# A change to a kernel

A Trainium2 kernel in raw Bass. Each change is traced through the code before it is run; then its result is given, and at the end why.

## The inputs

The reference program's inputs, by name, type and shape:

~~~text
L0_attn_x: float32 [2, 1024, 128]
L0_attn_Wq: float32 [128, 128]
L0_attn_bq: float32 [128]
L0_attn_Wk: float32 [128, 128]
L0_attn_bk: float32 [128]
L0_attn_Wv: float32 [128, 128]
L0_attn_bv: float32 [128]
L0_attn_Wo: float32 [128, 128]
L0_attn_bo: float32 [128]
L0_ffn_ln1_w: float32 [128]
L0_ffn_ln1_b: float32 [128]
L0_ffn_ln2_w: float32 [128]
L0_ffn_ln2_b: float32 [128]
L0_ffn_smha_sim: float32 [128, 8]
L0_ffn_smha_gates: float32 [8]
L0_ffn_q_proj: float32 [8, 128, 128]
L0_ffn_k_proj: float32 [8, 128, 128]
L0_ffn_v_proj: float32 [8, 128, 128]
L0_ffn_o_proj: float32 [8, 128, 128]
L0_ffn_moe_sim: float32 [128, 8]
L0_ffn_moe_gates: float32 [8]
L0_ffn_w1: float32 [8, 128, 128]
L0_ffn_w2: float32 [8, 128, 128]
~~~

## The kernel

This version passes the check below. Parts that the changes do not touch are left out, as marked.

~~~python
from contextlib import ExitStack
import concourse.bass as bass
from concourse import mybir
ALU = mybir.AluOpType
ACT = mybir.ActivationFunctionType
AX = mybir.AxisListType
F32 = mybir.dt.float32
F32R = mybir.dt.float32r
BF16 = mybir.dt.bfloat16
P = 128
EPS = 1e-5
MASKED = -3.0e38
def preln_layer(nc, x, Wq, bq, Wk, bk, Wv, bv, Wo, bo, ln1_w, ln1_b, ln2_w, ln2_b,
                smha_sim, smha_gates, q_proj, k_proj, v_proj, o_proj, moe_sim, moe_gates, w1, w2, out):
    NB, S, C = x.shape
    NH = 16
    D = C // NH
    NE = q_proj.shape[0]
    NT = S // P
    HALF = 512
    NHF = S // HALF
    TPH = HALF // P
    PT = NB * TPH
    assert C == P and NB == 2 and NE * C == 1024 and NT == 8
    GH = 4
    NG = NH // GH
# ... lines 27 to 47 stand in the diff
            return stack.enter_context(nc.sbuf_tensor(name, shape, dt))
        def sem(name):
            return ctx.enter_context(nc.semaphore(name))
        ps = ctx.enter_context(nc.psum_tensor("ps", [P, 8, 512], F32))
        psf = ps[:, :, :].rearrange("p a b -> p (a b)")
        ident = tensor("ident", [P, P], F32)
        identb = tensor("identb", [P, P], BF16)
        maskb = tensor("maskb", [P, P], BF16)
        spread = tensor("spread", [P, NE, P], BF16)
        before = tensor("before", [P, NE, NE], BF16)
        ones = tensor("ones", [P, P], F32)
# ... lines 59 to 61 left out
        bcol = tensor("bcol", [P, 4], F32)
        lncol = tensor("lncol", [P, 4], F32)
        bv_row = tensor("bv_row", [P, P], F32)
        bo_row = tensor("bo_row", [P, P], F32)
        gates = tensor("gates", [P, 2, NE], F32)
        sims = tensor("sims", [P, 4, NE], F32)
        simsq = tensor("simsq", [P, 2 * NE], F32)
        simn2 = tensor("simn2", [P, 2 * NE], F32)
        simrn = tensor("simrn", [P, 2 * NE], F32)
        wnat = tensor("wnat", [P, 4, P], F32)
        wT = tensor("wT", [P, 4, P], F32)
        X = tensor("X", [P, NB * NT, P], F32)
        U = tensor("U", [P, NB * NT, P], F32)
        nT = tensor("nT", [P, NB * S], F32)
# ... lines 76 to 78 left out
        powout = tensor("powout", [P, NB, 2, NT], F32)
        tmp8 = tensor("tmp8", [P, 4, NT], F32)
        sumq = tensor("sumq", [P, NB * NHF], F32)
        sumx = tensor("sumx", [P, NB], F32)
        cvec = tensor("cvec", [P, NB], F32)
        cvecb = tensor("cvecb", [P, NB, P], F32)
        row_add = tensor("row_add", [P, NB, P], F32)
        whi = tensor("whi", [P, NW, NE * C], F32R)
        wlo = tensor("wlo", [P, NW, NE * C], F32R)
        HT = tensor("HT", [P, NB * S], F32)
        wraw = tensor("wraw", [P, 2, NE * C], F32)
        SQ = wraw[:, 0, :]
        RP = tensor("RP", [P, NHF, PT, 3 * NE], BF16)
        RPT = tensor("RPT", [P, NHF, S], BF16)
        rw = tensor("rw", [P, NHF, PT, NE], F32)
        gt = tensor("gt", [P, NHF, 3, PT, NE], F32)
        cmp_ = wraw[:, 1, :].bitcast(BF16)[:, 0:2 * PT * NE * NE].rearrange("p (t i j e) -> p t i j e", t=2, i=PT, j=NE)
        g1 = tensor("g1", [P, 6, PT], F32)
# ... lines 97 to 103 stand in the diff
        vst = tensor("vst", [P, 2, NT, GH, 32], F32, early)
        tanhs = tensor("tanhs", [P, 4, 2, HALF], F32, early)
        hout = tensor("hout", [P, 2, HALF], F32, early)
        early.close()
        HS = tensor("HS", [P, NB * NT, P], F32)
        sring = tensor("sring", [P, 3, HALF], F32)
        shi = tensor("shi", [P, 3, HALF], F32R)
        slo = tensor("slo", [P, 3, HALF], F32R)
        qT = tensor("qT", [P, NB * NHF, HALF], F32)
        kT = tensor("kT", [P, NB * NHF, HALF], F32)
        vT = tensor("vT", [P, 2, HALF], F32)
        V = tensor("V", [P, NB * NT, P], F32)
        prob = tensor("prob", [P, 2, S], F32)
# ... lines 117 to 119 left out
        rwn = tensor("rwn", [P, NHF, PT, NE], F32)
        ahi = tensor("ahi", [P, NB * S], F32R)
        alo = tensor("alo", [P, NB * S], F32R)
        gel = tensor("gel", [P, 2, HALF], F32)
# ... lines 124 to 128 left out
        s_small = sem("small_loaded")
        s_const = sem("consts_made")
        s_id = sem("ident_made")
        s_pool = sem("pool_step")
        s_dve = sem("dve_step")
        s_powin = sem("pow_inputs")
        s_pow = sem("pow_results")
        s_xn = sem("xn_ready")
        s_job = sem("job_products")
# ... lines 138 to 148 stand in the diff
        s_tanh = sem("tanh_done")
        s_pair = sem("tanh_pairs_used")
        s_head = sem("heads_emptied")
        s_ht = [sem(f"heads_moved{u}") for u in range(2)]
        s_wraw = [sem(f"wraw_loaded{u}") for u in range(2)]
        s_wsplit = sem("weights_split")
        s_o1 = sem("out_proj_ready")
# ... lines 156 to 165 left out
        s_rpT = sem("rw_partsT")
        s_rpt = sem("rpt_ready")
        s_bc = sem("bcast_ready")
        s_s = sem("scaled_ready")
        s_shi = sem("scaled_hi")
        s_slo = sem("scaled_lo")
        s_mm = sem("steps_done")
# ... lines 173 to 178 stand in the diff
        s_rows = sem("logit_rows_ready")
        s_rowsc = sem("logit_rows_copied")
        s_rwn = sem("gates_over_rowsum")
        s_op2 = sem("oproj_second_ready")
        s_esc = sem("experts_scaled")
        s_pool2 = sem("pool_sums")
        s_qk = sem("qk_copied")
# ... lines 186 to 204 left out
        s_moe = sem("moe_copied")
        s_mtr = sem("moe_turned")
        s_fin = sem("fin_ready")
        s_out = [sem(f"out_stored{u}") for u in range(2)]
        SCORES = 3 + NHF * NG * NT * 2
        NS = NB * NHF * NE
        LAG = 3
# ... lines 212 to 218 stand in the diff
                  logits=10, exp=10, ranks=11, weights=12, rw=13, rpt=14)
        ring_jobs = []
        for m in range(NB * NHF):
            for e in range(NE):
                ring_jobs.append(("bc", m, e))
                if e == 3 and m:
                    ring_jobs.append(("v", m - 1, 0))
        RING = {j: n for n, j in enumerate(ring_jobs)}
# ... lines 227 to 229 left out
        LOGITS_T = (((7, 7), (5, 6)), ((0, 1), (5, 6)))
        LOGITS = ((7, 7), (2, 7))
        RW_TURNED = (7, 7, 2, 7)
        def op_bank(T, k):
            if T < PT:
# ... lines 235 to 238 left out
        def place(T):
            m = T // TPH
            return m % NB, m // NB * TPH + T % TPH
        def tile_of(b, i):
            return (i // TPH * NB + b) * TPH + i % TPH
        def score_bank(T):
            if T < PT:
# ... lines 246 to 252 left out
        def pt_until(T):
            return sum(1 for j in ptjobs if j[0] <= T)
        GR = 4 * NE
        def rows_of(c):
            return U[0:2 * GR, c * PT:(c + 1) * PT, :].rearrange("p i c -> p (i c)")
        def toks(c, b):
            return slice(c * S + b * HALF, c * S + (b + 1) * HALF)
        block = ctx.enter_context(nc.Block())
        @block.sync
        def _(sp):
            xv = x.rearrange("b (i p) c -> b p i c", p=P)
            for c in range(NHF):
                for b in range(NB):
                    m = c * NB + b
                    sp.dma_start(X[:, m * TPH:(m + 1) * TPH, :], xv[b, :, c * TPH:(c + 1) * TPH]).then_inc(s_x[c], 16)
                if c == 0:
                    for n, w in enumerate((Wq, Wk, Wv, Wo)):
                        sp.dma_start(wnat[:, n, :], w).then_inc(s_wnat, 16)
            def load_weight(n):
                if n >= 2:
                    sp.wait_ge(s_wsplit, n - 1)
                src = (q_proj, k_proj, v_proj, o_proj, w1, w2)[n]
                sp.dma_start(wraw[:, n % 2, :].rearrange("p (e n) -> p e n", e=NE),
# ... lines 276 to 306 stand in the diff
                sp.wait_ge(s_head, 2 + G + 1)
                half, g = divmod(G, NG)
                for j in range(GH):
                    for b in range(NB):
                        h = g * GH + j
                        sp.dma_start(HT[D * h:D * h + D, toks(half, b)],
                                     hout[32 * j + D * b:32 * j + D * b + D, G % 2, :]).then_inc(s_ht[G % 2], 16)
            ov = out.rearrange("b (i p) c -> b p i c", p=P)
            for m in range(NB * NHF):
                c, b = divmod(m, NB)
                sp.wait_ge(s_fin, m + 1)
                sp.dma_start(ov[b, :, c * TPH:(c + 1) * TPH, :],
                             fin[:, m * TPH:(m + 1) * TPH, :]).then_inc(s_out[m % 2], 16)
            for u in range(2):
                sp.wait_ge(s_out[u], 16 * NB * NHF // 2)
        @block.gpsimd
        def _(pool):
            pool.memset(ident[:, :], 0.0).then_inc(s_pool, 1)
            pool.memset(warm[:, :], 0.0).then_inc(s_const, 1)
# ... lines 326 to 329 left out
            pool.memset(ones[:, :], 1.0).then_inc(s_const, 1)
            pool.memset(start[:, 0:1], 0.0).then_inc(s_pair, 2)
            pool.memset(start[:, 1:2], 0.0).then_inc(s_head, 2)
            pool.memset(sims[:, 2:4, :], 0.0).then_inc(s_simz, 1)
# ... lines 334 to 337 left out
            pool.memset(identb[:, :], 0.0).then_inc(s_pool, 1)
            pool.memset(vst[:, 0, :, :, :], 0.0).then_inc(s_const, 1)
            pool.memset(vst[:, 1, :, :, :], 0.0).then_inc(s_const, 1)
            def power(n, o, i):
                pool.wait_ge(s_powin, n)
                pool.tensor_tensor(o, i, minus_half[:, 0:i.shape[1]], ALU.pow).then_inc(s_pow, 1)
            def flat(t, b):
# ... lines 345 to 350 stand in the diff
            pool.affine_select(out=maskb[:, :], in_=maskb[:, :], compare_op=ALU.is_ge, fill=MASKED,
                               base=0, pattern=[[-1, P]], channel_multiplier=1).then_inc(s_const, 1)
            pool.affine_select(out=before[:, :, :], in_=before[:, :, :], compare_op=ALU.is_gt, fill=0.0,
                               base=0, pattern=[[1, NE], [-1, NE]], channel_multiplier=0).then_inc(s_const, 1)
            for a in range(3):
                if a:
                    pool.wait_ge(s_pool, 6 + a)
                pool.affine_select(out=spread[:, :, :], in_=spread[:, :, :], compare_op=ALU.not_equal, fill=1.0,
                                   base=-NE * a, pattern=[[-1, NE], [0, P]], channel_multiplier=1)\
                    .then_inc(s_pool if a < 2 else s_const, 1)
            power(3, simrn[:, :], simn2[:, :])
            def residual(b):
                pool.wait_ge(s_y, b + 1)
                pool.wait_ge(s_o1, 4)
                for i in range(NT):
                    ins = pool.tensor_scalar(HS[:, b * NT + i, :], X[:, b * NT + i, :],
                                             powout[:, b, 0, i:i + 1], powin[:, b, 1, i:i + 1],
                                             ALU.mult, ALU.add)
                ins.then_inc(s_hs, 1)
            def direction(b, n):
                power(n, g1[:, 2 * b + 1, :], g1[:, 2 * b, :])
            def low(n):
# ... lines 373 to 375 left out
                pool.tensor_tensor(slo[:, n % 3, :], sring[:, n % 3, :], shi[:, n % 3, :].bitcast(F32),
                                   ALU.subtract).then_inc(s_slo, 1)
            def add_scaled(T):
                pool.wait_ge(s_esc, T + 1)
                t = eterm[:, T % 2]
                pool.tensor_tensor(t[:, 0:2, :], t[:, 0:2, :], t[:, 2:4, :], ALU.add).then_inc(s_pool2, 1)
                pool.wait_ge(s_pool2, 2 * T + 1)
                pool.tensor_tensor(t[:, 0, :], t[:, 0, :], t[:, 1, :], ALU.add).then_inc(s_pool2, 1)
                pool.wait_ge(s_pool2, 2 * T + 2)
                pool.wait_ge(s_acc, T + 1)
                pool.tensor_tensor(HS[:, T, :], HS[:, T, :], t[:, 0, :], ALU.add).then_inc(s_added, 1)
            def sum_residuals(b):
                pool.wait_ge(s_added, (b + 1) * NT)
                xb = X[:, b * NT:(b + 1) * NT, :]
                pool.tensor_tensor(xb, xb, HS[:, b * NT:(b + 1) * NT, :], ALU.add).then_inc(s_xh, 1)
            def n2_low(b):
                pool.wait_ge(s_n2hi, b + 1)
                sl = slice(b * S, (b + 1) * S)
                pool.tensor_tensor(alo[:, sl], nT[:, sl], ahi[:, sl].bitcast(F32), ALU.subtract).then_inc(s_n2lo, 1)
# ... lines 395 to 426 left out
        def _(act):
            act.dma_start(bcol[:, 0:1], bq.rearrange("(p a) -> p a", a=1)).then_inc(s_small, 16)
            act.dma_start(bcol[:, 1:2], bk.rearrange("(p a) -> p a", a=1)).then_inc(s_small, 16)
            act.dma_start(bcol[:, 2:3], bv.rearrange("(p a) -> p a", a=1)).then_inc(s_small, 16)
            for n, a in enumerate((ln1_w, ln1_b, ln2_w, ln2_b)):
                act.dma_start(lncol[:, n:n + 1], a.rearrange("(p a) -> p a", a=1)).then_inc(s_small, 16)
            for t, a in ((bv_row, bv), (bo_row, bo)):
                act.dma_start(t[:, :], a.rearrange("(a c) -> a c", a=1).to_broadcast([P, P])).then_inc(s_small, 16)
            for n, a in enumerate((smha_gates, moe_gates)):
                act.dma_start(gates[:, n, :], a.rearrange("(a c) -> a c", a=1).to_broadcast([P, NE]))\
                    .then_inc(s_small, 16)
            for n, a in enumerate((smha_sim, moe_sim)):
                act.dma_start(sims[:, n, :], a).then_inc(s_small, 16)
            act.wait_ge(s_const, 1)
            act.activation(warm[:, 1:2], warm[:, 0:1], ACT.Tanh).then_inc(s_tanh, 3)
            nq = 0
            for n, (what, b, h, e) in enumerate(JOBS):
                if e != "act":
                    continue
                act.wait_ge(s_job, n + 1)
                src = ps[:, n % 8, :]
                if what == "wT":
                    act.activation(wT[:, :, :].rearrange("p a b -> p (a b)"), src, ACT.Copy).then_inc(s_jact, 1)
                elif what == "xT":
                    act.activation(nT[:, toks(b, h)], src, ACT.Copy).then_inc(s_jact, 1)
                else:
# ... lines 453 to 456 left out
                    if nq == 0:
                        act.wait_ge(s_small, 16 * 13)
                    if nq >= 2:
                        act.wait_ge(s_rest, nq - 1)
                    if sign < 0 and c == 0:
                        act.wait_ge(s_sums, 1)
                    act.activation(q32[:, nq % 2, :], src, ACT.Identity, bias=bias, scale=sign)
                    act.activation(parts[:, t, 0, b, c * HALF:(c + 1) * HALF], src, ACT.Identity,
                                   bias=bias, scale=sign).then_inc(s_jact, 1)
# ... lines 466 to 491 left out
            def squares(part, b):
                act.wait_ge(s_nT, 2 * part + b)
                act.activation(SQ[:, 0:S], nT[:, b * S:(b + 1) * S], ACT.Square).then_inc(s_sq, 1)
            def n2_high(b):
                act.activation(ahi[:, b * S:(b + 1) * S], nT[:, b * S:(b + 1) * S], ACT.Copy).then_inc(s_n2hi, 1)
# ... lines 497 to 520 left out
            def attn_hi(q):
                act.wait_ge(s_av, 2 * q + 2)
                act.activation(ahi[:, q * HALF:(q + 1) * HALF], ps[:, HEADS, :], ACT.Copy).then_inc(s_ahi, 1)
# ... lines 524 to 546 left out
            def scale_experts(T):
# ... lines 548 to 552 left out
                for e in range(NE // 2):
                    ins = act.activation(eterm[:, T % 2, e, :], ps[:, op_bank(T, 1), e * P:(e + 1) * P], ACT.Copy,
                                         scale=rwn[:, b, i, NE // 2 + e:NE // 2 + e + 1])
                ins.then_inc(s_esc, 1)
# ... lines 557 to 582 left out
            for n in range(NS):
# ... lines 584 to 591 left out
                if n == MH["exp"]:
                    gate_exp(1, 1)
        @block.vector
        def _(dve):
            steps = [0]
            def link(ins):
                steps[0] += 1
                ins.then_inc(s_dve, 1)
                dve.wait_ge(s_dve, steps[0])
            def statistics(src, b):
                for i in range(NT):
                    last = dve.bn_stats(stats[:, b * NT + i, :], src[:, b * NT + i, :])
                link(last)
                for i in range(NT):
# ... lines 606 to 648 stand in the diff
                for b in range(NB):
                    n = JOB[("v", c, b)]
                    dve.wait_ge(s_job, n + 1)
                    for k in range(TPH):
                        last = dve.scalar_tensor_tensor(
                            out=VP[:, c * TPH + k, :, b * D:(b + 1) * D],
                            in0=ps[:, n % 8, k * P:(k + 1) * P].rearrange("p (h d) -> p h d", d=D),
                            scalar=0.5 if b == 0 else -0.5,
                            in1=cvecb[:, b, :].rearrange("p (h d) -> p h d", d=D), op0=ALU.mult, op1=ALU.add)
                    last.then_inc(s_jdve, 1)
            jd = emptied(JOB[("v", 1, 1)])[1]
            dve.wait_ge(s_jdve, jd)
            dve.wait_ge(s_const, 4)
            def stage_v(G):
                if G >= 2:
                    dve.wait_ge(s_pair, 2 + NT * (G - 1))
                g = G % NG
# ... lines 666 to 702 stand in the diff
                dve.tensor_tensor(wlo[:, n, :], wraw[:, n % 2, :], whi[:, n, :].bitcast(F32),
                                  ALU.subtract).then_inc(s_wsplit, 1)
            for n in range(NW):
                split_weight(n)
            def take_heads(G):
                if G >= 2:
                    dve.wait_ge(s_ht[G % 2], 16 * GH * NB * (G // 2))
                dve.wait_ge(s_pair, 2 + NT * (G + 1))
                dve.tensor_copy(hout[:, G % 2, :], ps[:, 6 + (G % 2 if G < NG else 0), :]).then_inc(s_head, 1)
                if G + 2 < NHF * NG:
                    stage_v(G + 2)
            def add_x1(c):
                for b in range(NB):
                    m = c * NB + b
                    dve.wait_ge(s_o1, m + 1)
                    xb = X[:, m * TPH:(m + 1) * TPH, :].rearrange("p a b -> p (a b)")
                    dve.tensor_tensor(xb, ps[:, OUT1[c][b], :], xb, ALU.add).then_inc(s_x1, 1)
            def x1_statistics(b):
                dve.wait_ge(s_x1, NB * (b + 1))
                m_, v_ = statistics(X, b)
                link(dve.tensor_scalar(powin[:, b, 0, :], v_, EPS, None, ALU.add))
                link(dve.reciprocal(tmp8[:, 0, :], powin[:, b, 0, :]))
                link(dve.tensor_tensor(tmp8[:, 1, :], tmp8[:, 0, :], v_, ALU.mult))
                dve.tensor_scalar(powin[:, b, 1, :], tmp8[:, 1, :], EPS, None, ALU.add).then_inc(s_powin, 1)
            def x1_norms(b):
                dve.wait_ge(s_pow, 4 + 2 * b)
                link(dve.tensor_tensor(tmp8[:, 2 + b, :], powout[:, b, 0, :], powout[:, b, 1, :], ALU.mult))
                dve.scalar_tensor_tensor(out=powin[:, b, 1, :], in0=mv[:, b * NT:(b + 1) * NT, 0], scalar=-1.0,
                                         in1=powout[:, b, 0, :], op0=ALU.mult, op1=ALU.mult).then_inc(s_y, 1)
                normalise(b, tmp8[:, 2 + b, :], s_u)
            def normed_early(b):
                dve.wait_ge(s_uT, b + 1)
                dve.tensor_scalar(nT[:, toks(0, b)], ps[:, 7, :], lncol[:, 0:1], lncol[:, 1:2],
                                  ALU.mult, ALU.add).then_inc(s_nTe, 1)
                dve.wait_ge(s_nTe, b + 1)
                sl = toks(0, b)
                dve.tensor_tensor(SQ[:, sl], nT[:, sl], nT[:, sl], ALU.mult).then_inc(s_sqe, 1)
# ... lines 740 to 747 left out
            def gate_norm(part, b):
                dve.wait_ge(s_log, 2 * part + b + 1)
                L = ps[:, LOGITS[part][b], :].rearrange("p (i e) -> p i e", e=2 * GR)
                dve.tensor_scalar(g1[:, 2 * b, :], L[:, :, GR], 1e-24, None, ALU.max).then_inc(s_powin, 1)
            def gate_logits(part, b, npow):
                lg, gr, ex = gt[:, b, 0, :, :], gt[:, b, 1, :, :], gt[:, b, 2, :, :]
                L = ps[:, LOGITS[part][b], :].rearrange("p (i e) -> p i e", e=2 * GR)[:, :, part * NE:(part + 1) * NE]
                dve.wait_ge(s_pow, npow)
                link(dve.tensor_tensor(lg, L, wide(g1[:, 2 * b + 1, :]), ALU.mult))
                link(dve.tensor_tensor(lg, lg, gates[:, part:part + 1, :].to_broadcast(full), ALU.subtract))
                link(dve.tensor_scalar(gr, lg, 0.0, None, ALU.max))
                link(dve.tensor_reduce(g1[:, 4, :], gr, AX.X, ALU.max))
                dve.tensor_tensor(ex, gr, wide(g1[:, 4, :]), ALU.subtract).then_inc(s_gex, 1)
                others = lg.unsqueeze(2).to_broadcast([P, NT, NE, NE])
                own = lg.unsqueeze(3).to_broadcast([P, NT, NE, NE])
                dve.tensor_tensor(cmp_[:, 0], others, own, ALU.is_gt)
                link(dve.tensor_tensor(cmp_[:, 1], others, own, ALU.is_equal))
            def gate_ranks(b):
                lg, gr, ss = gt[:, b, 0, :, :], gt[:, b, 1, :, :], g1[:, 5, :]
                link(dve.tensor_tensor(cmp_[:, 1], cmp_[:, 1],
                                       before[:, :, :].unsqueeze(1).to_broadcast([P, NT, NE, NE]), ALU.mult))
                link(dve.tensor_tensor(cmp_[:, 0], cmp_[:, 0], cmp_[:, 1], ALU.add))
                link(dve.tensor_reduce(lg, cmp_[:, 0], AX.X, ALU.add))
                link(dve.tensor_scalar(ss, g1[:, 4, :], 0.0, None, ALU.is_le))
                link(dve.scalar_tensor_tensor(out=lg, in0=lg, scalar=2.0, in1=wide(ss), op0=ALU.is_lt, op1=ALU.mult))
                link(dve.scalar_tensor_tensor(out=lg, in0=gr, scalar=0.0, in1=lg, op0=ALU.is_gt, op1=ALU.max))
            def gate_weights(part, b):
                lg, ex, ss = gt[:, b, 0, :, :], gt[:, b, 2, :, :], g1[:, 5, :]
                dve.wait_ge(s_gexo, 2 * part + b + 1)
                link(dve.tensor_tensor(ex, ex, lg, ALU.mult))
                link(dve.tensor_reduce(ss, ex, AX.X, ALU.add))
                link(dve.reciprocal(ss, ss))
                r = rw[:, b, :, :]
                link(dve.tensor_tensor(r, ex, wide(ss), ALU.mult))
                rp = RP[:, b, :, :]
                link(dve.tensor_copy(rp[:, :, 0:NE], r))
                link(dve.tensor_tensor(lg, r, rp[:, :, 0:NE], ALU.subtract))
                link(dve.tensor_copy(rp[:, :, NE:2 * NE], lg))
                dve.tensor_tensor(rp[:, :, 2 * NE:3 * NE], lg, rp[:, :, NE:2 * NE], ALU.subtract).then_inc(s_rp, 1)
            def rpt_copy(n, b):
                dve.wait_ge(s_rpT, n)
                dve.tensor_copy(RPT[0:3 * NE, b, :], ps[0:3 * NE, RW_TURNED[n - 1], :].bitcast(BF16))\
# ... lines 790 to 795 stand in the diff
            x1_norms(0)
            for b in range(NB):
                normed_early(b)
            take_heads(5)
            for b in range(NB):
                copy_rows(0, 0, b)
            gate_norm(0, 0)
# ... lines 803 to 809 left out
            def maxima(T):
# ... lines 811 to 813 left out
                link(dve.tensor_reduce(mx[:, 0, T:T + 1], psf[:, col:col + (i + 1) * P], AX.X, ALU.max))
                dve.tensor_scalar(mx[:, 1, T:T + 1], mx[:, 0, T:T + 1], -SMAX_SCALE, None,
                                  ALU.mult).then_inc(s_nb, 1)
            def attn_low(q):
                dve.wait_ge(s_ahi, q + 1)
                sl = slice(q * HALF, (q + 1) * HALF)
                dve.tensor_tensor(alo[:, sl], ps[:, HEADS, :], ahi[:, sl].bitcast(F32),
                                  ALU.subtract).then_inc(s_alo, 1)
# ... lines 822 to 826 left out
            for r, (kind, m, e) in enumerate(ring_jobs):
# ... lines 828 to 837 left out
                dve.tensor_tensor(sring[:, n % 3, :], ps[:, RING0 + r % 2, :], nT[:, toks(b, hf)],
                                  ALU.mult).then_inc(s_s, 1)
# ... lines 840 to 865 left out
            dve.tensor_copy(V[:, m * TPH:(m + 1) * TPH, :].rearrange("p a b -> p (a b)"), ps[:, 2, :]).then_inc(s_v, 1)
            def gates_over_rowsum(b):
                dve.wait_ge(s_exp, (b + 1) * NT)
                own = rowsum[:, b * NT:(b + 1) * NT]
                link(dve.reciprocal(own, own))
                dve.tensor_tensor(rwn[:, b], rw[:, b], own.unsqueeze(2).to_broadcast([P, NT, NE]),
                                  ALU.mult).then_inc(s_rwn, 1)
                dve.wait_ge(s_rwn, b + 1)
            def add_experts(T):
                dve.wait_ge(s_op, T + 2)
                for e in range(NE // 2):
                    for t in (T, T + 1):
# ... lines 878 to 880 left out
                        ins = dve.scalar_tensor_tensor(out=HS[:, t, :], in0=ps[:, op_bank(t, 0), e * P:(e + 1) * P],
                                                       scalar=rwn[:, b, i, e:e + 1], in1=HS[:, t, :],
                                                       op0=ALU.mult, op1=ALU.add)
                        if e < NE // 2 - 1:
                            ins.then_inc(s_dve, 1)
                            steps[0] += 1
                        else:
                            ins.then_inc(s_acc, 1)
            def second_statistics(b):
                dve.wait_ge(s_added, (b + 1) * NT)
                m_, v_ = statistics(HS, b)
                dve.tensor_scalar(powin[:, b, 0, :], v_, EPS, None, ALU.add).then_inc(s_powin, 1)
            def second_norm(b, npow):
                dve.wait_ge(s_pow, npow)
# ... lines 895 to 927 left out
            def moe_out(m):
                dve.wait_ge(s_mtr, m + 1)
                dve.wait_ge(s_xh, m // NHF + 1)
                dve.tensor_tensor(fin[:, m * TPH:(m + 1) * TPH, :].rearrange("p a b -> p (a b)"), ps[:, 7, :],
                                  X[:, m * TPH:(m + 1) * TPH, :].rearrange("p a b -> p (a b)"),
                                  ALU.add).then_inc(s_fin, 1)
            for n in range(NS):
# ... lines 935 to 939 left out
                dve.tensor_tensor(sring[:, (NS + n) % 3, :], ps[:, 2 + n % 2, :], gel[:, n % 2, :],
                                  ALU.mult).then_inc(s_s, 1)
# ... lines 942 to 960 left out
            moe_end(NB * NHF - 1)
            moe_out(NB * NHF - 1)
        @block.tensor
        def _(pe):
# ... lines 965 to 969 left out
            for n, (what, b, h, e) in enumerate(JOBS):
                if n >= 8:
                    eng, cnt = emptied(n - 8)
                    pe.wait_ge(s_jact if eng == "act" else s_jdve, cnt)
                bank = ps[:, n % 8, :]
                if what == "wT":
                    pe.wait_ge(s_wnat, 64)
# ... lines 977 to 1004 stand in the diff
            pe.wait_ge(s_jdve, sum(1 for j in JOBS if j[3] == "dve"))
            def scores(i, slot, kc, pair):
                for j in range(2):
                    h = 2 * pair + j
                    col = (i % 3) * 1024 + j * 512
                    last = pe.matmul(psf[:, col:col + 512], ops_k[:, slot, h, kc * P:(kc + 1) * P],
                                     ops_q[:, slot, h, :], start=True, stop=True)
                last.then_inc(s_score, 1)
            def heads(k, slot, bank):
                kc = k % NT
                for j in range(GH):
                    last = pe.matmul(ps[32 * j:32 * j + 32, bank, :], vst[:, slot, kc, j, :],
                                     tanhs[:, (2 * k + j // 2) % 4, j % 2, :], start=(kc == 0), stop=(kc == NT - 1))
                last.then_inc(s_pair, 1)
            with pe.Fori(0, NG // 2) as gg:
                def loop_heads(k):
                    u = k // NT
                    if k % NT == 0:
                        pe.wait_ge(s_head, 2 * gg + (u + 1))
                    pe.wait_ge(s_tanh, 32 * gg + (3 + 2 * k + 2))
                    heads(k, u, 6 + u)
# ... lines 1026 to 1032 stand in the diff
                        elif i >= 3:
                            pe.wait_ge(s_tanh, 32 * gg + (i + 1))
                        scores(i, u, k % NT, i % 2)
                    if k % NT == 1:
                        pe.wait_ge(s_vst, 2 * gg + (u + 1))
                    if k:
                        loop_heads(k - 1)
                loop_heads(2 * NT - 1)
            def out_one(c, b):
                for i in range(TPH):
                    t0 = (c * NB + b) * HALF + i * P
                    last = pe.matmul(ps[:, OUT1[c][b], i * P:(i + 1) * P], HT[:, t0:t0 + P], wT[:, 3, :],
                                     start=True, stop=True)
                last.then_inc(s_o1, 1)
            def turn_u(part, c, b):
                pe.wait_ge(s_u, 2 * part + c + 1)
                for i in range(TPH):
                    last = pe.transpose(ps[:, TURNED[part][c][b], i * P:(i + 1) * P],
                                        U[:, c * PT + b * TPH + i, :], ident[:, :])
                last.then_inc(s_uT, 1)
            def logit_rows(part, c, b):
                bank = LOGITS_T[part][c][b]
                pe.matmul(ps[0:GR, bank, :], sims[:, :, :].rearrange("p a b -> p (a b)"), nT[:, toks(c, b)],
                          start=True, stop=True)
                pe.matmul(ps[GR:2 * GR, bank, :], ones[:, 0:GR], SQ[:, b * HALF:(b + 1) * HALF],
                          start=True, stop=True).then_inc(s_rows, 1)
            def logits(part, c):
                pe.wait_ge(s_rowsc, 2 * (2 * part + c) + 2)
                for i in range(PT):
# ... lines 1062 to 1064 left out
            def turn_rw(n, c):
                pe.wait_ge(s_rp, n)
                for i in range(PT):
                    last = pe.transpose(ps[0:3 * NE, RW_TURNED[n - 1], :].bitcast(BF16)[:, i * P:(i + 1) * P],
                                        RP[:, c, i, :], identb[:, :])
                last.then_inc(s_rpT, 1)
            def late_heads(k):
                if k == 0:
                    pe.wait_ge(s_head, 2 + NG - 1)
                elif k % NT == 0:
                    pe.wait_ge(s_head, 2 + NG + k // NT)
                pe.wait_ge(s_tanh, 64 + 3 + 2 * k + 2)
                heads(k, k // NT % 2, 6)
# ... lines 1078 to 1084 stand in the diff
                    elif i >= 3:
                        pe.wait_ge(s_tanh, 64 + i + 1)
                    scores(i, G % 2, k % NT, i % 2)
                if k % NT == 1:
# ... lines 1089 to 1096 stand in the diff
                if k == AH["out"][1]:
                    pe.wait_ge(s_x1, 1)
                    out_one(0, 1)
                if k == AH["turn"][0]:
                    turn_u(0, 0, 0)
                if k == AH["turn"][1]:
                    pe.wait_ge(s_nTe, 1)
                    turn_u(0, 0, 1)
                if k == AH["rows"][0]:
# ... lines 1106 to 1108 left out
                if k == AH["rows"][1]:
                    pe.wait_ge(s_rowsc, 1)
                    logit_rows(0, 0, 1)
                if k == AH["tokens"]:
                    logits(0, 0)
                if k == AH["rw"]:
                    pe.wait_ge(s_const, 8)
                    turn_rw(1, 0)
            late_heads(NG * NT - 1)
            pe.wait_ge(s_tanh, SCORES)
            def broadcast(n, b, hf, e, bank):
                last = pe.matmul(ps[:, bank, :], spread[:, e, :], RPT[:, b, hf * HALF:(hf + 1) * HALF],
                                 start=True, stop=True)
                last.then_inc(s_bc, 1)
            def qk(T):
# ... lines 1124 to 1127 left out
                elif T == PT:
# ... lines 1129 to 1187 left out
            for n in range(NS):
# ... lines 1189 to 1196 left out
                for k, w in enumerate((WQ, WK, WV)):
# ... lines 1198 to 1202 left out
                    sl = slice(e * C, (e + 1) * C)
# ... lines 1204 to 1208 left out
                if n == CH["out"]:
                    pe.wait_ge(s_head, 2 + NHF * NG)
                    for u in range(2):
                        pe.wait_ge(s_ht[u], 16 * GH * NB * NG)
# ... lines 1213 to 1235 left out
            def oproj(T):
                if T == 0:
                    pe.wait_ge(s_v, NB * NHF)
                    pe.wait_ge(s_qk, 2 * NB * NHF)
# ... lines 1240 to 1242 left out
                for k, t in ((0, T), (0, T + 1), (1, T), (1, T + 1)):
# ... lines 1244 to 1250 left out
                    sl = slice(k * 512, (k + 1) * 512)
# ... lines 1252 to 1265 left out
            pe.wait_ge(s_acc, PT)
            pe.wait_ge(s_esc, PT)
# ... lines 1268 to 1279 left out
            def first_layer(n):
# ... lines 1281 to 1286 left out
                sl = slice(e * C, (e + 1) * C)
                three_pass(ps[:, n % 2, :], whi[:, W1, sl], wlo[:, W1, sl], ahi[:, toks(b, hf)],
                           alo[:, toks(b, hf)], True, True).then_inc(s_int, 1)
# ... lines 1290 to 1297 left out
            def second_layer(n):
# ... lines 1299 to 1303 left out
                sl = slice(e * C, (e + 1) * C)
# ... lines 1305 to 1359 left out
~~~

## The check

Each version is built for the chip and then run in the instruction-level simulator with its race detector on. The run must end, and the outputs must be finite and agree with the reference within bounds. A version can fail by a data race, a semaphore race, a deadlock, NaN or inf, wrong values, a read of memory that it has not written, or a refusal by the build. The simulator fills memory that was never written with NaN and refuses most reads of bytes that still belong to an earlier tile.

## Change 1, to the kernel above

~~~diff
--- before.py
+++ after.py
@@ -27,21 +27,21 @@
     R = NB * D
     SMAX_SCALE = float(C) ** -0.5
     Q_, K_ = 0, 1
-    BLOCKS = [3, 3, 2]
-    OP_DMAS = 2 * len(BLOCKS)
+    PAIRS = [(0, 0), (0, 1), (0, 2), (1, 0), (1, 1), (1, 2), (2, 0), (2, 1)]
+    OP_DMAS = 2 * len(PAIRS)
     NW = 6
     WQ, WK, WV, WO, W1, W2 = range(NW)
-    JOBS = [("wT", 0, 0, "act"), ("xT", 0, 0, "dve"), ("xT", 0, 1, "act")]
+    JOBS = [("wT", 0, 0, "act"), ("xT", 0, 0, "act"), ("xT", 0, 1, "act")]
     JOBS += [(w, 0, b, "act") for w in "qk" for b in range(NB)]
-    JOBS += [("xT", 1, 0, "dve"), ("xT", 1, 1, "act")]
-    JOBS += [(w, 1, b, "act") for w in "qk" for b in range(NB)]
+    JOBS += [("xT", 1, 0, "act"), ("xT", 1, 1, "act")]
+    JOBS += [(w, 1, b, "act") for w in "kq" for b in range(NB)]
     JOBS += [("v", c, b, "dve") for c in range(NHF) for b in range(NB)]
-    JOBS += [("sums", 0, 0, "dve"), ("rows", 0, 0, "dve")]
     JOB = {j[:3]: n for n, j in enumerate(JOBS)}
     NJ = len(JOBS)
     def emptied(n):
         e = JOBS[n][3]
         return e, sum(1 for j in JOBS[:n + 1] if j[3] == e)
+    SPLITS = [(Q_, 0, 0), (Q_, 0, 1), (K_, 0, 0), (K_, 0, 1), (K_, 1, 0), (K_, 1, 1), (Q_, 1, 0), (Q_, 1, 1)]
     qk_parts = nc.dram_tensor("qk_parts", [2, 3, P, NB, S], BF16, kind="Internal").ap()
     with ExitStack() as ctx:
         def tensor(name, shape, dt, stack=ctx):
@@ -97,7 +97,7 @@
         early = ExitStack()
         parts = tensor("parts", [P, 2, 3, NB, S], BF16, early)
         q32 = tensor("q32", [P, 2, HALF], F32, early)
-        rest = tensor("rest", [P, HALF], F32, early)
+        rest = tensor("rest", [P, 2, HALF], F32, early)
         ops_k = tensor("ops_k", [P, 2, GH, S], BF16, early)
         ops_q = tensor("ops_q", [P, 2, GH, HALF], BF16, early)
         VP = tensor("VP", [P, NT, NH, R], F32, early)
@@ -138,11 +138,13 @@
         s_jact = sem("job_emptied_by_act")
         s_jdve = sem("job_emptied_by_dve")
         s_rest = sem("qk_rest_taken")
+        s_mid = sem("qk_middle_taken")
         s_split = sem("qk_split")
         s_sums = sem("sums_inputs")
         s_cvec = sem("cvec_ready")
         s_gtan = sem("gates_tanh")
-        s_qd = sem("parts_in_dram")
+        s_kd = sem("k_parts_in_dram")
+        s_qd = [sem(f"q_parts{c}_in_dram") for c in range(NHF)]
         s_ops = [sem(f"ops_loaded{u}") for u in range(2)]
         s_vst = sem("v_staged")
         s_score = sem("scores_ready")
@@ -173,6 +175,10 @@
         s_qksum = sem("qk_sums")
         s_rptz = sem("rpt_cleared")
         s_added = sem("experts_added")
+        s_sumd = sem("batch_sums_ready")
+        s_cvt = sem("batch_sums_taken")
+        s_addrow = sem("added_rows_ready")
+        s_rowadd = sem("added_rows_taken")
         s_simz = sem("sims_cleared")
         s_nTe = sem("part0_n1_ready")
         s_sqe = sem("part0_sq_ready")
@@ -212,7 +218,7 @@
         MOE_SUM = (4, 4, 5, 4)
         MOE_OUT = (19, 23, 29)
         OPROJ_AT = (9, 10, 11, 12)
-        AH = dict(out=(6, 8), turn=(14, 16), rows=(18, 20), tokens=22, exp=26, rw=29)
+        AH = dict(sums=1, add=3, out=(6, 8), turn=(14, 16), rows=(18, 20), tokens=22, exp=26, rw=29)
         CH = dict(out=3, x1=5, stats=6, power=7, norms=9, turn=9, normed=11, squares=11, rows=12, copy=13,
                   tokens=13, norm=14, direction=14, logits=15, exp=15, weights=15, rw=15, rpt=15, residual=24)
         MH = dict(norms=1, turn=2, normed=3, squares=4, rows=5, copy=6, tokens=7, norm=8, direction=8,
@@ -276,31 +282,35 @@
                              src.rearrange("e c n -> c e n")).then_inc(s_wraw[n % 2], 16)
             load_weight(0)
             load_weight(1)
-            sp.wait_ge(s_split, 4 * NB)
-            for g in range(NG):
-                rows = slice(32 * g, 32 * g + 32)
-                for t in (Q_, K_):
-                    sp.dma_start(qk_parts[t, :, rows].rearrange("a r b s -> r a (b s)"),
-                                 parts[rows, t].rearrange("r a b s -> r a (b s)")).then_inc(s_qd, 16)
+            def write_parts(n):
+                t, c, b = SPLITS[n]
+                sl = slice(c * HALF, (c + 1) * HALF)
+                sp.wait_ge(s_split, n + 1)
+                sp.dma_start(qk_parts[t, :, :, b, sl].rearrange("a r s -> r a s"), parts[:, t, :, b, sl])\
+                    .then_inc(s_kd if t == K_ else s_qd[c], 16)
+            for n in range(6):
+                write_parts(n)
             def load_group(G):
                 half, g = divmod(G, NG)
                 if G >= 2:
                     sp.wait_ge(s_score, 16 * (G - 1))
-                for i, nj in enumerate(BLOCKS):
-                    r0 = sum(BLOCKS[:i]) * R
-                    own = qk_parts[:, :, 32 * g:32 * g + 32].rearrange("t a (h d) b s -> t a h (d b) s", d=D)
-                    for j in range(nj):
-                        rows = slice(r0 + j * R, r0 + (j + 1) * R)
-                        sp.dma_start(ops_q[rows, G % 2, :, :],
-                                     own[Q_, i, :, :, half * HALF:(half + 1) * HALF].rearrange("h r s -> r h s"))\
+                own = qk_parts[:, :, 32 * g:32 * g + 32].rearrange("t a (h d) b s -> t a (d b) h s", d=D)
+                def load(ops, t, sl):
+                    for r, pair in enumerate(PAIRS):
+                        sp.dma_start(ops[r * R:(r + 1) * R, G % 2, :, :], own[t, pair[t], :, :, sl])\
                             .then_inc(s_ops[G % 2], 16)
-                        sp.dma_start(ops_k[rows, G % 2, :, :], own[K_, j].rearrange("h r s -> r h s"))\
-                            .then_inc(s_ops[G % 2], 16)
-            sp.wait_ge(s_qd, 2 * 16 * NG)
+                load(ops_q, Q_, slice(half * HALF, (half + 1) * HALF))
+                if G == 0:
+                    sp.wait_ge(s_kd, 16 * 4)
+                load(ops_k, K_, slice(0, S))
+            sp.wait_ge(s_qd[0], 16 * 2)
             load_group(0)
             load_group(1)
             for n in range(2, NW):
                 load_weight(n)
+            write_parts(6)
+            write_parts(7)
+            sp.wait_ge(s_qd[1], 16 * 2)
             for G in range(NHF * NG):
                 if G + 2 < NHF * NG:
                     load_group(G + 2)
@@ -345,6 +355,13 @@
                 return t[:, b].rearrange("p a i -> p (a i)")
             for b in range(NB):
                 power(b + 1, powout[:, b, 0, :], powin[:, b, 0, :])
+            def low_part(nq):
+                t, c, b = SPLITS[nq]
+                dst = parts[:, t, :, b, c * HALF:(c + 1) * HALF]
+                pool.wait_ge(s_mid, nq + 1)
+                pool.tensor_tensor(dst[:, 2, :], rest[:, nq % 2, :], dst[:, 1, :], ALU.subtract).then_inc(s_split, 1)
+            for n in range(len(SPLITS)):
+                low_part(n)
             pool.wait_ge(s_pool, 6)
             pool.affine_select(out=identb[:, :], in_=identb[:, :], compare_op=ALU.not_equal, fill=1.0,
                                base=0, pattern=[[-1, P]], channel_multiplier=1).then_inc(s_const, 1)
@@ -606,43 +623,39 @@
                     last = dve.bn_aggr(mv[:, b * NT + i, :], stats[:, b * NT + i, :])
                 link(last)
                 return mv[:, b * NT:(b + 1) * NT, 0], mv[:, b * NT:(b + 1) * NT, 1]
+            dve.wait_ge(s_small, 16 * 13)
+            dve.tensor_scalar(bcol[:, 3:4], bcol[:, 1:2], -1.0, None, ALU.mult).then_inc(s_sums, 1)
             for b in range(NHF):
                 dve.wait_ge(s_x[b], 32)
                 m_, v_ = statistics(X, b)
                 dve.tensor_scalar(powin[:, b, 0, :], v_, EPS, None, ALU.add).then_inc(s_powin, 1)
-            def normalise(b, r, sem_):
-                for i in range(NT):
+            def normalise(b, r, sem_, only=None):
+                for i in range(PT) if only is None else range(only * TPH, (only + 1) * TPH):
                     last = dve.tensor_scalar(U[:, b * NT + i, :], X[:, b * NT + i, :], mv[:, b * NT + i, 0:1],
                                              r[:, i:i + 1], ALU.subtract, ALU.mult)
                 last.then_inc(sem_, 1)
             def empty(n, fn):
                 dve.wait_ge(s_job, n + 1)
                 fn(ps[:, n % 8, :]).then_inc(s_jdve, 1)
-            def split_rest(nq, t, c, b):
+            def split_rest(nq):
+                t, c, b = SPLITS[nq]
                 dst = parts[:, t, :, b, c * HALF:(c + 1) * HALF]
                 n = JOB[("qk"[t], c, b)]
                 dve.wait_ge(s_jact, emptied(n)[1])
-                if nq:
-                    dve.wait_ge(s_split, nq)
-                ins = dve.tensor_tensor(rest[:, :], q32[:, nq % 2, :], dst[:, 0, :], ALU.subtract)
+                if nq >= 2:
+                    dve.wait_ge(s_split, nq - 1)
+                ins = dve.tensor_tensor(rest[:, nq % 2, :], q32[:, nq % 2, :], dst[:, 0, :], ALU.subtract)
                 ins.then_inc(s_rest, 1)
                 dve.wait_ge(s_rest, nq + 1)
-                link(dve.tensor_copy(dst[:, 1, :], rest[:, :]))
-                dve.tensor_tensor(dst[:, 2, :], rest[:, :], dst[:, 1, :], ALU.subtract).then_inc(s_split, 1)
+                dve.tensor_copy(dst[:, 1, :], rest[:, nq % 2, :]).then_inc(s_mid, 1)
             dve.wait_ge(s_pow, 1)
-            normalise(0, powout[:, 0, 0, :], s_xn)
-            empty(JOB[("xT", 0, 0)], lambda src: dve.tensor_copy(nT[:, toks(0, 0)], src))
+            for b in range(NB):
+                normalise(0, powout[:, 0, 0, :], s_xn, b)
             dve.wait_ge(s_pow, 2)
-            normalise(1, powout[:, 1, 0, :], s_xn)
-            dve.wait_ge(s_small, 16 * 13)
-            dve.tensor_scalar(bcol[:, 3:4], bcol[:, 1:2], -1.0, None, ALU.mult).then_inc(s_sums, 1)
-            split_rest(0, Q_, 0, 0)
-            split_rest(1, Q_, 0, 1)
-            empty(JOB[("xT", 1, 0)], lambda src: dve.tensor_copy(nT[:, toks(1, 0)], src))
-            split_rest(2, K_, 0, 0)
-            split_rest(3, K_, 0, 1)
-            for n, (t, h) in enumerate(((Q_, 0), (Q_, 1), (K_, 0), (K_, 1))):
-                split_rest(4 + n, t, 1, h)
+            for b in range(NB):
+                normalise(1, powout[:, 1, 0, :], s_xn, b)
+            for n in range(6):
+                split_rest(n)
             link(dve.tensor_scalar(cvecb[:, 0, :], bv_row[:, :], 0.5, None, ALU.mult))
             link(dve.tensor_scalar(cvecb[:, 1, :], bv_row[:, :], -0.5, None, ALU.mult))
             for c in range(NHF):
@@ -666,37 +679,38 @@
                 dve.tensor_copy(vst[:, G % 2, :, :, 0:R], VP[:, :, g * GH:(g + 1) * GH, :]).then_inc(s_vst, 1)
             stage_v(0)
             stage_v(1)
+            split_rest(6)
+            split_rest(7)
             link(dve.tensor_tensor(simsq[:, :], sims[:, 0:2, :].rearrange("p a b -> p (a b)"),
                                    sims[:, 0:2, :].rearrange("p a b -> p (a b)"), ALU.mult))
             dve.wait_ge(s_jact, emptied(JOB[("xT", 1, 1)])[1])
             link(dve.tensor_reduce(sumq[:, :], nT[:, :].rearrange("p (m s) -> p m s", s=HALF), AX.X, ALU.add))
             dve.tensor_tensor(sumx[:, :], sumq[:, 0:NB], sumq[:, NB:2 * NB], ALU.add).then_inc(s_sums, 1)
-            n = JOB[("sums", 0, 0)]
-            dve.wait_ge(s_job, n + 1)
-            dve.tensor_scalar(simn2[:, :], ps[:, n % 8, 0:2 * NE], 1e-24, None, ALU.max).then_inc(s_powin, 1)
-            dve.tensor_scalar(cvec[:, :], ps[:, n % 8, 2 * NE:2 * NE + NB], 0.5, None, ALU.mult).then_inc(s_jdve, 1)
-            dve.wait_ge(s_jdve, emptied(n)[1])
-            link(dve.tensor_scalar(tmp8[:, 0, 0:1], bcol[:, 2:3], 0.5 * S, None, ALU.mult))
-            link(dve.tensor_tensor(cvec[:, :], cvec[:, :], tmp8[:, 0, 0:1].to_broadcast([P, NB]), ALU.add))
-            for b in range(NB):
-                last = dve.tensor_scalar(cvecb[:, b, :], ones[:, :], cvec[:, b:b + 1], None, ALU.mult)
-            last.then_inc(s_cvec, 1)
-            n = JOB[("rows", 0, 0)]
-            dve.wait_ge(s_job, n + 1)
-            for b in range(NB):
-                last = dve.tensor_tensor(row_add[:, b, :], ps[:, n % 8, b * P:(b + 1) * P], bo_row[:, :], ALU.add)
-            last.then_inc(s_jdve, 1)
-            dve.wait_ge(s_jdve, emptied(n)[1])
-            for m in range(NB * NHF):
-                b = m % NB
-                xb = X[:, m * TPH:(m + 1) * TPH, :]
-                last = dve.tensor_tensor(xb, xb, row_add[:, b:b + 1, :].to_broadcast([P, TPH, P]), ALU.add)
-            link(last)
+            def batch_sums():
+                dve.wait_ge(s_sumd, 1)
+                dve.tensor_scalar(simn2[:, :], ps[:, 7, 0:2 * NE], 1e-24, None, ALU.max).then_inc(s_powin, 1)
+                link(dve.tensor_scalar(cvec[:, :], ps[:, 7, 2 * NE:2 * NE + NB], 0.5, None, ALU.mult))
+                link(dve.tensor_scalar(tmp8[:, 0, 0:1], bcol[:, 2:3], 0.5 * S, None, ALU.mult))
+                link(dve.tensor_tensor(cvec[:, :], cvec[:, :], tmp8[:, 0, 0:1].to_broadcast([P, NB]), ALU.add))
+                for b in range(NB):
+                    last = dve.tensor_scalar(cvecb[:, b, :], ones[:, :], cvec[:, b:b + 1], None, ALU.mult)
+                last.then_inc(s_cvec, 1)
+            def add_rows():
+                dve.wait_ge(s_addrow, 1)
+                for b in range(NB):
+                    last = dve.tensor_tensor(row_add[:, b, :], ps[:, 7, b * P:(b + 1) * P], bo_row[:, :], ALU.add)
+                last.then_inc(s_rowadd, 1)
+                dve.wait_ge(s_rowadd, 1)
+                for m in range(NB * NHF):
+                    b = m % NB
+                    xb = X[:, m * TPH:(m + 1) * TPH, :]
+                    last = dve.tensor_tensor(xb, xb, row_add[:, b:b + 1, :].to_broadcast([P, TPH, P]), ALU.add)
+                link(last)
+                dve.wait_ge(s_pow, 3)
+                link(dve.tensor_tensor(sims[:, 0:2, :].rearrange("p a b -> p (a b)"),
+                                       sims[:, 0:2, :].rearrange("p a b -> p (a b)"), simrn[:, :], ALU.mult))
             dve.wait_ge(s_gtan, 1)
             link(dve.tensor_scalar(gates[:, :, :], gates[:, :, :], 0.5, 0.5, ALU.mult, ALU.add))
-            dve.wait_ge(s_pow, 3)
-            link(dve.tensor_tensor(sims[:, 0:2, :].rearrange("p a b -> p (a b)"),
-                                   sims[:, 0:2, :].rearrange("p a b -> p (a b)"), simrn[:, :], ALU.mult))
             def split_weight(n):
                 dve.wait_ge(s_wraw[n % 2], 16 * (n // 2 + 1))
                 link(dve.tensor_copy(whi[:, n, :], wraw[:, n % 2, :]))
@@ -790,6 +804,8 @@
                     .then_inc(s_rpt, 1)
             for G in range(NG):
                 take_heads(G)
+            batch_sums()
+            add_rows()
             add_x1(0)
             take_heads(4)
             x1_statistics(0)
@@ -977,28 +993,17 @@
                     for k in range(4):
                         last = pe.transpose(bank[:, k * P:(k + 1) * P], wnat[:, k, :], ident[:, :])
                 elif what == "xT":
-                    pe.wait_ge(s_xn, b + 1)
+                    pe.wait_ge(s_xn, 2 * b + h + 1)
                     for k in range(TPH):
                         last = pe.transpose(bank[:, k * P:(k + 1) * P], U[:, b * NT + h * TPH + k, :], ident[:, :])
                 elif what in "qk":
-                    if h == 0 and what == "q":
-                        pe.wait_ge(s_jact, emptied(JOB[("xT", b, 1)])[1])
-                        pe.wait_ge(s_jdve, emptied(JOB[("xT", b, 0)])[1])
+                    if what == "q":
+                        pe.wait_ge(s_jact, emptied(JOB[("xT", b, h)])[1])
                     last = pe.matmul(bank, wT[:, "qk".index(what), :], nT[:, toks(b, h)], start=True, stop=True)
                 elif what == "v":
                     for k in range(TPH):
                         t0 = (b * NB + h) * HALF + k * P
                         last = pe.matmul(bank[:, k * P:(k + 1) * P], nT[:, t0:t0 + P], wT[:, 2, :],
-                                         start=True, stop=True)
-                elif what == "sums":
-                    pe.wait_ge(s_sums, 2)
-                    pe.wait_ge(s_const, 2)
-                    pe.matmul(bank[:, 0:2 * NE], ones[:, :], simsq[:, :], start=True, stop=True)
-                    last = pe.matmul(bank[:, 2 * NE:2 * NE + NB], wT[:, 2, :], sumx[:, :], start=True, stop=True)
-                else:
-                    pe.wait_ge(s_cvec, 1)
-                    for k in range(NB):
-                        last = pe.matmul(bank[:, k * P:(k + 1) * P], cvecb[:, k, :], wT[:, 3, :],
                                          start=True, stop=True)
                 last.then_inc(s_job, 1)
             pe.wait_ge(s_jact, sum(1 for j in JOBS if j[3] == "act"))
@@ -1026,7 +1031,7 @@
                 for k in range(2 * NT):
                     u = k // NT
                     if k % NT == 0:
-                        pe.wait_ge(s_ops[u], 256 * gg + 256)
+                        pe.wait_ge(s_ops[u], 16 * OP_DMAS * gg + 16 * OP_DMAS)
                     for i in (2 * k, 2 * k + 1):
                         if i == 0:
                             pe.wait_ge(s_tanh, 32 * gg + 3)
@@ -1078,7 +1083,7 @@
             for k in range(NG * NT):
                 G = NG + k // NT
                 if k % NT == 0:
-                    pe.wait_ge(s_ops[G % 2], 256 * (G // 2 + 1))
+                    pe.wait_ge(s_ops[G % 2], 16 * OP_DMAS * (G // 2 + 1))
                 for i in (2 * k, 2 * k + 1):
                     if i == 0:
                         pe.wait_ge(s_tanh, 64 + 3)
@@ -1089,8 +1094,21 @@
                     pe.wait_ge(s_vst, G + 1)
                 if k:
                     late_heads(k - 1)
+                if k == AH["sums"]:
+                    pe.wait_ge(s_head, 2 + NG)
+                    pe.wait_ge(s_sums, 2)
+                    pe.wait_ge(s_const, 2)
+                    pe.matmul(ps[:, 7, 0:2 * NE], ones[:, :], simsq[:, :], start=True, stop=True)
+                    pe.matmul(ps[:, 7, 2 * NE:2 * NE + NB], wT[:, 2, :], sumx[:, :],
+                              start=True, stop=True).then_inc(s_sumd, 1)
+                if k == AH["add"]:
+                    pe.wait_ge(s_cvec, 1)
+                    for b in range(NB):
+                        last = pe.matmul(ps[:, 7, b * P:(b + 1) * P], cvecb[:, b, :], wT[:, 3, :],
+                                         start=True, stop=True)
+                    last.then_inc(s_addrow, 1)
                 if k == AH["out"][0]:
-                    pe.wait_ge(s_head, 2 + NG)
+                    pe.wait_ge(s_rowadd, 1)
                     for u in range(2):
                         pe.wait_ge(s_ht[u], 16 * GH * NB * 2)
                     out_one(0, 0)
~~~

### Trace

**Step 1. The diff, in order.**
- Constants: `PAIRS` replaces `BLOCKS`; `OP_DMAS` = 16. `JOBS` puts every xT job on ACT, orders the second half `"kq"` and drops "sums" and "rows". `SPLITS` is new.
- `rest` becomes two slots.
- Semaphores: `s_mid`, `s_kd`, `s_qd[2]`, `s_sumd`, `s_cvt`, `s_addrow`, `s_rowadd`.
- `AH` gains `sums=1, add=3`.
- SP: `write_parts` per (t, c, b); `load_group` loads by pair; parts 6 and 7 are written after the weights.
- Pool: `low_part` computes the third bf16 part.
- DVE: bcol negation first; `normalise` by halves; `split_rest` loses its third operation; splits 6 and 7 move after `stage_v(1)`; `batch_sums` and `add_rows` become functions called after `take_heads(3)`.
- PE: waits for xT, q and k change; sums and rows use bank 7 in the late loop; `s_ops` thresholds use `OP_DMAS`.

**Step 2. Operand loads.** R = NB*D = 16 and there are eight pairs, so rows 0 to 127 are covered. The removed loops gave (i, j) = (0,0), (0,1), (0,2), (1,0), (1,1), (1,2), (2,0), (2,1), exactly `PAIRS`. In `(d b)` the d step is NB*S and the b step is S, so they merge. `own[t, pair[t], :, :, sl]` is [16, 4, n], which equals the destination `ops[r * R:(r + 1) * R, G % 2, :, :]`. Each group makes 16 DMAs, worth 256, and `16 * OP_DMAS` is 256. The counts agree.

**Step 3. DRAM parts.** Does each load wait for its writes? `SPLITS[0:6]` holds two Q writes of c=0 and four K writes. `s_qd[0]` reaches 32 and `s_kd` reaches 64, and both waits ask for the full totals, so no partial DMA count can satisfy them. Parts 6 and 7 bring `s_qd[1]` to 32 before `load_group(4)`, the first group with half = 1. Groups 2 and 3 read half 0 of Q and all of K. This is ordered.

**Step 4. Split chain.** ACT fills `q32[:, nq % 2, :]` after `s_rest >= nq - 1`, so slot reuse at nq=2 follows the read of split 0. DVE reuses `rest` at nq=2 after `s_split >= 1`, which is Pool's `low_part(0)`. Pool waits `s_mid >= nq + 1`; before that increment DVE waited `s_rest >= nq + 1`, so both Pool inputs are complete. ACT meets q00, q01, k00, k01, k10, k11, q10, q11, the same order as `SPLITS`. Both Pool operands are in SBUF, which is legal. Lines 453 to 456, which set `sign` and `bias`, are left out.

**Step 5. First jobs on PE.** The indices are 0 wT, 1 xT00, 2 xT01, 3 q00, 4 q01, 5 k00, 6 k01, 7 xT10, 8 xT11, 9 k10, 10 k11, 11 q10, 12 q11, 13 to 16 v. The xT wait is `2 * b + h + 1`, so 1, 2, 3, 4, and four calls of `normalise` with `only` give those. q00 waits `s_jact >= 2` and q01 waits 3. k00 and k01 follow q00 and q01 on PE, so their nT reads are covered by those earlier waits.

**Step 6. Is the same true of the second half?** The only data wait is:

`if what == "q": pe.wait_ge(s_jact, emptied(JOB[("xT", b, h)])[1])`

Job 9 is k10. It reads `nT[:, toks(1, 0)]`, written by ACT when it empties job 7, and that completes at `s_jact` = 8. Job 9 is not "q", so only the bank wait applies: `emptied(1)` gives `s_jact >= 2`. Job 10 likewise waits for 3 where it needs 9. Waits for 8 and 9 come only at jobs 11 and 12, after the k matmuls. The removed condition had q first in each half and waited for both xT halves; the new order `"kq"` removes that cover.

**Step 7. Can another wait order it?** PE's waits before job 9 include `s_xn >= 4` (DVE's normalised U, not ACT's copy into nT) and, on `s_jact`, at most 3 (q01's; job 8's `emptied(0)` asks for a count of 1). Neither implies ACT's job 7. The actual timing makes it worse: ACT's job 5 is nq=2 and needs `s_rest >= 1`, while `split_rest(0)` stands on DVE after all four `normalise` calls. Job 6 needs `s_rest >= 2`. ACT must pass two activations for each of jobs 5 and 6 before job 7. PE, once `s_xn` is 4, has four transposes and then goes straight to k10. The read therefore most likely precedes the write, over bytes of nT that no printed earlier line has written, so NaN may enter as well. The Trainium skill's overview says that engines run independently and only a semaphore orders them. This is an unordered PE read and ACT write of the same SBUF bytes, on every schedule.

**Step 8. Bank 7 in the late loop.** At k=1 PE waits `s_head >= 6`. It starts at 2, and `take_heads(0..3)` gives 6, so DVE has finished with bank 7. The sums matmuls write it; `batch_sums` waits `s_sumd`, and `s_cvec` comes after a link on the `cvec` read. At k=3 PE waits `s_cvec` and writes columns 0 to 255, which `add_rows` reads after `s_addrow`. `out_one(0, 0)` waits `s_rowadd`. The late heads use bank 6, so nothing overlaps here.

**Step 9. Cycles.** At k=1 PE needs `s_vst >= 5`, from `stage_v(4)` inside `take_heads(2)`, before `batch_sums`. At k=9 it needs 6, from `take_heads(3)`. `late_heads(8)` needs `s_head >= 7`, from `take_heads(4)`, after `add_x1(0)`, whose inputs are issued at k=6 and k=8. No cycle appears. Pool's `low_part(7)` waits on DVE after `stage_v(1)`, whose `s_const >= 4` is met by memsets (warm, ones, two vst) ahead of it.

**Step 10. Remaining places.** The bcol negation waits for all 13 small loads and brings `s_sums` to 1; the `sumx` line brings it to 2. `simn2` raises `s_powin` to 3 after the two statistics, and `add_rows` waits `s_pow >= 3` before scaling `sims`. `rest` grows by 2 KiB per partition; the total cannot be formed from the printed lines.

**Step 11. Weighing.** One certain fault was found: jobs 9 and 10 read nT with no ordering after ACT's jobs 7 and 8. The race detector should report this pair early in the run. NaN from unwritten nT bytes is the rival symptom of the same missing wait, and ranks second because the access pair is unordered whatever the timing. The forecast is a data race on nT.

Verdict before the run: it fails with a data race (chance of passing: 3 in 100).

### Result

The version read memory that it had not written, or went out of bounds.

~~~text
RuntimeError: Attempt to read data for sbuf tensor nT (id: 28) accessed memory that's uninitialized
~~~

## Trying a fix

Steps 6 and 7 already found this fault: jobs 9 and 10, k10 and k11, read `nT` without waiting for `s_jact` 8 and 9. The message names `nT` as uninitialized, the symptom that step 11 ranked second. Each k matmul needs the wait for its own xT copy.

~~~diff
--- before.py
+++ after.py
@@ -998,6 +998,5 @@
                         last = pe.transpose(bank[:, k * P:(k + 1) * P], U[:, b * NT + h * TPH + k, :], ident[:, :])
                 elif what in "qk":
-                    if what == "q":
-                        pe.wait_ge(s_jact, emptied(JOB[("xT", b, h)])[1])
+                    pe.wait_ge(s_jact, emptied(JOB[("xT", b, h)])[1])
                     last = pe.matmul(bank, wT[:, "qk".index(what), :], nT[:, toks(b, h)], start=True, stop=True)
                 elif what == "v":
~~~

With the wait unconditional, k10 waits for 8 and k11 for 9, so both reads follow ACT's copies; the other jobs gain only waits that are already met. No cycle arises: ACT reaches job 7 once `split_rest(0)` and `split_rest(1)` raise `s_rest` to 2, and those need only q00 and q01. The v jobs come after all these waits. A later fault in the left-out lines or the new bank 7 chain may have been hidden, so a pass is likely but not sure. Chance of passing: 82 in 100.

The patched version passed the check.

The pass confirms that the missing wait for the xT copies was the only thing this check caught; the patched version was not run on a chip. The patch cures the fault. It gives up no sound overlap, and the printed lines show no other place to mend. The forecast says that the first two splits "need only q00 and q01"; they also stand behind `s_pow >= 2` and the `normalise` calls.

## Why change 1 failed

The deciding rule is in the Trainium skill's overview: engines run independently and only semaphores order them. Before the change, q came first in each half and waited for both xT copies, so PE's program order covered the k job behind it. A chip would be harmed by the loss of that cover, since PE could multiply stale SBUF bytes.

The trace in hindsight. Steps 6 and 7 found the missing wait and counted it correctly. Step 11 chose the wrong report. It put the unwritten bytes second "because the access pair is unordered whatever the timing", assuming without support that the race detector speaks first. It also took their symptom to be NaN, though the check lists a read of unwritten memory as a failure of its own.

Step 7 had the evidence: it found no printed earlier writer of those bytes, and ACT held back while PE went on. A read that runs before the first write can be refused at that read, before the write that would complete a racing pair. Which report comes first where both apply is the checker's behaviour, shown here by the message. The trace named no second fault, and the patched version showed none.

To carry over. When a job list is reordered, recompute for each job the semaphore count its input needs, since a wait under one job kind may have covered the kinds behind it. If the unordered read is a matmul's, of SBUF bytes with no earlier writer, and the writer is held back, expect the unwritten read to be reported rather than a race.
